# A change to a kernel

A Trainium2 kernel in raw Bass. Each change is traced through the code before it is run; then its result is given, and at the end why.

## The inputs

From the reference program:

~~~python
kernel_name = 'mk_prb_d1_jaxref_r8_7f3f34'
~~~

The reference program's inputs, by name, type and shape:

~~~text
L0_attn_X: float32 [8, 512, 128]
L0_attn_W_q: float32 [128, 128]
L0_attn_W_k: float32 [32, 128]
L0_attn_W_v: float32 [32, 128]
L0_attn_W_o: float32 [128, 128]
L0_ffn_centroids: float32 [8, 128]
L0_ffn_gamma: float32 [8, 128]
L0_ffn_beta: float32 [8, 128]
L0_ffn_W1: float32 [8, 512, 128]
L0_ffn_b1: float32 [8, 512]
L0_ffn_W2: float32 [8, 128, 512]
L0_ffn_b2: float32 [8, 128]
~~~

## The kernel

This version passes the check below. Parts that the changes do not touch are left out, as marked.

~~~python
from contextlib import ExitStack
import numpy as np
import concourse.bass as bass
from concourse import mybir
F32 = mybir.dt.float32
BF16 = mybir.dt.bfloat16
I32 = mybir.dt.int32
ALU = mybir.AluOpType
ACT = mybir.ActivationFunctionType
AX = mybir.AxisListType.X
P = 128
NB = 8
NI = 4
NK = NB * NI
S = 512
D = 128
NH = 16
NG = 4
NS = NB * NG
E = 8
F = 512
EPS = 1e-5
SCALE = 1.0 / float(np.sqrt(np.float32(8)))
NT = (NK * P + E * (P - 1)) // P
ROW = 1168
# ... lines 26 to 29 left out
XW = D + 4
C_TOK, C_RS = D, D + 1
NY = NK * P + NT * P
# ... lines 33 to 38 stand in the diff
       (0, [(0, 2, 0), (0, 0, 384)]), (1, [(0, 2, 0), (0, 0, 384)]),
       (0, [(1, 2, 0), (1, 0, 384)]), (1, [(1, 2, 0), (1, 0, 384)]),
       (0, [(0, 1, 0), (1, 1, 256)]), (1, [(0, 1, 0), (1, 1, 256)])]
MXC = [0, 1, 2, 3, 4, 6, 8, 10, 12, 14, 16]
SCU = [(1, [(0, 1, 0, 0)]), (0, [(0, 1, 0, 0)]), (1, [(1, 1, 0, 0)]), (0, [(1, 1, 0, 0)]),
# ... lines 44 to 47 left out
NU = 10
CUTS = [(4, 0), (8, 1), (8, 3), (10, 2)]
CUT = [0, 1, 3, 2]
LAST = 2
# ... lines 52 to 69 stand in the diff
        for j in range(NU):
            add(t["mx"], W * n + j // 2, (n, j))
            add(t["sc"], W * n + SO + j // 2, (n, j))
# ... lines 73 to 77 left out
        if b < NB - 1:
            add(t["od"], W * n + HO, n)
            if g == NG - 1:
                for kind, after in (("rc", 3), ("den", 6), ("dload", 9), ("mix", 12), ("wo", 13)):
                    add(t[kind], W * n + HO + after, b)
        else:
            add(t["Ot"], W * n + HO, n)
# ... lines 85 to 106 stand in the diff
    return t
def misc_uses(t, first, last):
    uses = []
    def use(kind, s, after, items):
        uses.extend((kind, i, s, s + after) for i in items)
    for s in range(first, last):
# ... lines 113 to 120 stand in the diff
        use("dn", s, 1, t["dn"].get(s, []))
        use("pv", s, OO - PO, [n for n, j in t["pv"].get(s, []) if j == 0])
        use("up", s, 1, t["up"].get(s, []))
        use("Ot", s, 1, t["Ot"].get(s, []))
# ... lines 125 to 133 stand in the diff
        held[m] = (out, (kind, i))
    return got
def tiles(t):
    cost = {"up": 4, "dn": 4, "in": 1, "wo": 4, "Ot": 2, "aT": 2}
    def load(s):
        return (sum(c * len(t[kind].get(s, [])) for kind, c in cost.items())
                + sum((4, 3, 2, 1)[j] for n, j in t["pv"].get(s, [])))
    def place(kind, item, s):
        while True:
            add(t[kind], s, item)
            if load(s) <= 8 and assign(misc_uses(t, s - 6, s + 6), False):
                return s
            t[kind][s].pop()
# ... lines 147 to 167 stand in the diff
        def ps(name, shape, dt=F32):
            return ctx.enter_context(nc.psum_tensor(name, shape, dt))
        def dram(name, shape, dt=F32):
            return nc.dram_tensor(name, shape, dt, kind="Internal").ap()
        def sem(name):
            return ctx.enter_context(nc.semaphore(name))
        xs_d = dram("xs_d", (NT * P, XW))
# ... lines 175 to 185 left out
        sinT = cst[:, K_SIN:K_SIN + 256].rearrange("p (i c) -> p i c", i=NI)
        wq = sb("wq", [P, P])
# ... lines 188 to 193 stand in the diff
        rt = sb("rt", [P, NI, 64])
        xnT = sb("xnT", [P, S])
        xrT = sb("xrT", [P, S])
# ... lines 197 to 200 left out
        Qop = sb("Qop", [P, 2, NH // 2, S], BF16)
        Kop = sb("Kop", [P, 2, NG, S], BF16)
        V = sb("V", [P, NK, NG, 32])
        PT = [sb(f"PT{i}", [P, NU * 512]) for i in range(2)]
        st1 = sb("st1", [P, NK, 6])
        mv1 = sb("mv1", [P, NK, 2])
        rs1, nb1, vr1 = (sb(n, [P, NK]) for n in ("rs1", "nb1", "vr1"))
        mx = sb("mx", [P, 2, 2, 2, NI])
        nm = sb("nm", [P, 2, 2, 2, 2, NI], BF16)
        mT = sb("mT", [32, 2, P], BF16)
        O = sb("O", [P, 2, S])
        den = sb("den", [P, S])
        rc = sb("rc", [P, 64])
# ... lines 214 to 220 stand in the diff
        h1 = sb("h1", [P, 2, 4, P])
        yt = sb("yt", [P, 2, D])
        sc = sb("sc", [P, NK, E])
# ... lines 224 to 231 left out
        posi = sb("posi", [P, NK], I32)
        widx = sb("widx", [P, NT], I32)
        MX = [ps(f"MX{i}", [P, 512]) for i in range(3)]
# ... lines 235 to 241 stand in the diff
        ld_m = [sem(f"ld_m{q}") for q in range(2)]
# ... lines 243 to 249 stand in the diff
        ld_yg = [sem(f"ld_yg{b}") for b in range(NB)]
        p_xrT, p_K, p_Q, p_V, p_xnT, p_rsc = (sem(n) for n in ("p_xrT", "p_K", "p_Q", "p_V", "p_xnT", "p_rsc"))
        p_mx, p_sc, p_mT, p_pv, p_wo = (sem(n) for n in ("p_mx", "p_sc", "p_mT", "p_pv", "p_wo"))
        p_Ot, p_aT, p_rt, p_xT, p_up, p_dn = (sem(n) for n in ("p_Ot", "p_aT", "p_rt", "p_xT", "p_up", "p_dn"))
        v_bn, v_ag, v_var, v_rcp, v_rs, v_n0 = (sem(n) for n in ("v_bn", "v_ag", "v_var", "v_rcp", "v_rs", "v_n0"))
        v_rope, v_v2, v_rs2 = (sem(n) for n in ("v_rope", "v_v2", "v_rs2"))
        v_kr, v_k2, v_qr, v_q2, v_V, v_sc = (sem(n) for n in ("v_kr", "v_k2", "v_qr", "v_q2", "v_V", "v_sc"))
        v_mx, v_nm, v_rc, v_attn, v_acc, v_rden, v_att = (sem(n) for n in (
            "v_mx", "v_nm", "v_rc", "v_attn", "v_acc", "v_rden", "v_att"))
        v_rt, v_smx, v_oh, v_alpha, v_tot, v_rtm, v_pos, v_widx = (sem(n) for n in (
            "v_rt", "v_smx", "v_oh", "v_alpha", "v_tot", "v_rtm", "v_pos", "v_widx"))
        v_hT, v_y, v_fin = (sem(n) for n in ("v_hT", "v_y", "v_fin"))
        a_sqrt, a_con, a_xrT, a_k0, a_k1, a_q0, a_q1 = (sem(n) for n in (
            "a_sqrt", "a_con", "a_xrT", "a_k0", "a_k1", "a_q0", "a_q1"))
        a_n, a_xnT, a_ex, a_mT, a_O = (sem(n) for n in ("a_n", "a_xnT", "a_ex", "a_mT", "a_O"))
# ... lines 265 to 286 stand in the diff
            return g_mask, 4 * n + CUT[j] + 1
        def loaded(b):
            return (ld_first, 192) if b == 0 else (ld_op[b % 2], 192 * ((b + 1) // 2))
        def acted(t):
            return 16 * (t // 2 + 1)
        def sync_program(e):
            def load_x(b):
                e.dma_start(X[:, NI * b:NI * b + NI, :], X_d[b].rearrange("(i p) d -> p i d", p=P)).then_inc(l_x[b], 16)
            def load_pad(u):
                for par in range(2):
                    e.dma_start(Kop[64 * par + ROWS:64 * par + ROWSM, u, :, :].bitcast(F32).rearrange("p g s -> p (g s)"),
                                pad_d).then_inc(l_pad[u], 16)
# ... lines 299 to 303 left out
            def first_part(a):
                for r, part in enumerate(QPART):
                    if part == a:
                        for o in (0, 64):
                            e.dma_start(Qop[o + 8 * r:o + 8 * r + 8, 0, :, :], qp[o:o + 64, a, :]).then_inc(ld_first, 16)
# ... lines 309 to 313 left out
            def operands(b, c):
                u, par = b % 2, c // 2
# ... lines 316 to 356 left out
            def load_tile(t):
                e.wait_ge(st_x, 16 * NK)
                if t >= 3:
                    e.wait_ge(p_xT, t - 2)
                    e.wait_ge(g_tid, t - 2)
# ... lines 362 to 367 stand in the diff
                load_x(b)
            e.dma_start(cst[:, K_EARLY:KW], cst_d[:, K_EARLY:KW]).then_inc(l_t, 16)
            store_k(0)
            e.wait_ge(a_q1, 1)
# ... lines 372 to 377 stand in the diff
                for b in at("K", s - 3):
                    store_k(b)
                for b in at("Q", s - 3):
# ... lines 381 to 410 left out
        def tensor_program(e):
# ... lines 412 to 422 left out
            def router(b):
                o = claim("rsc", b)
                e.wait_ge(a_xnT, b + 1)
                for i in range(NI):
                    t = e.matmul(o[:, i * E:i * E + E], xnT[:, i * P:i * P + P], cen[:, :], start=True, stop=True)
                t.then_inc(p_rsc, 1)
# ... lines 429 to 434 left out
            def project_k(b):
                o = claim("K", b)
                e.wait_ge(a_xrT, b + 1)
# ... lines 438 to 440 left out
            def project_q(b):
                o = claim("Q", b)
                e.wait_ge(a_xrT, b + 1)
                e.matmul(o[:, :], wq[:, :], xrT[:, :], start=True, stop=True).then_inc(p_Q, 1)
            def project_v(b):
                o = claim("V", b)
                e.wait_ge(a_xrT, b + 1)
                for i in range(NI):
                    t = e.matmul(o[:, i * 32:i * 32 + 32], xrT[:, i * P:i * P + P], wkv[:, 32:64], start=True, stop=True)
                t.then_inc(p_V, 1)
            def max_unit(n, j):
# ... lines 452 to 467 stand in the diff
                o = claim("mT", n)[:, :].bitcast(BF16)
                e.wait_ge(v_nm, 2 * n + 2)
# ... lines 470 to 473 left out
            def score_unit(n, j):
                b, g, u, q, k = n // NG, n % NG, n // NG % 2, n % 2, NU * n + j
                par, blocks = SCU[j]
# ... lines 477 to 490 stand in the diff
                b, g, q = n // NG, n % NG, n % 2
                e.wait_ge(*probs(n, j))
# ... lines 493 to 501 left out
            def product(b):
# ... lines 503 to 506 left out
                else:
                    e.wait_ge(a_aT, 1)
# ... lines 509 to 511 left out
            def turn_heads(n):
                q = n % 2
                o = claim("Ot", n)
                e.wait_ge(a_O, n + 1)
# ... lines 516 to 518 left out
            def turn_att():
                o = claim("aT", NB - 1)
                e.wait_ge(v_att, NG)
# ... lines 522 to 530 left out
            def tile_in(t):
                o = claim("xT", t)
# ... lines 533 to 539 stand in the diff
                    m = e.matmul(o[:, c * P:c * P + P], w[:, C_W1 + c * P:C_W1 + c * P + P], hT[:, t % 2, :],
# ... lines 541 to 562 stand in the diff
                    for n, j in units[i:i + 1]:
                        max_unit(n, j)
                    for n, j in scores[i:i + 1]:
                        score_unit(n, j)
                for b in at("wo", s):
                    product(b)
                for n in at("mT", s):
# ... lines 570 to 579 stand in the diff
                for b in at("xrT", s):
                    turn_r(b)
                for b in at("K", s):
# ... lines 583 to 597 left out
        def vector_program(e):
            def stats(b):
                e.wait_ge(l_x[b], 16)
                for k in range(NI * b, NI * b + NI):
                    e.bn_stats(st1[:, k, :], X[:, k, :]).then_inc(v_bn, 1)
# ... lines 603 to 614 stand in the diff
                                       op1=ALU.mult).then_inc(v_rs, 1)
            def norm0():
                for k in range(NI):
                    e.tensor_scalar(xh[:, k, 0:D], X[:, k, :], mv1[:, k, 0:1], rs1[:, k:k + 1], ALU.subtract,
                                    ALU.mult).then_inc(v_n0, 1)
            def rope0():
# ... lines 621 to 624 left out
                e.wait_ge(l_c, 16)
                e.tensor_tensor(lo, xe, cosT, ALU.mult).then_inc(v_rope, 1)
                e.tensor_tensor(rt[:, :, :], xo, sinT, ALU.mult).then_inc(v_rope, 1)
                e.wait_ge(v_rope, 2)
                e.tensor_tensor(lo, lo, rt[:, :, :], ALU.subtract).then_inc(v_rope, 1)
                e.tensor_tensor(hi, xe, sinT, ALU.mult).then_inc(v_rope, 1)
                e.wait_ge(v_rope, 3)
                e.tensor_tensor(rt[:, :, :], xo, cosT, ALU.mult).then_inc(v_rope, 1)
                e.wait_ge(v_rope, 5)
                e.tensor_tensor(hi, hi, rt[:, :, :], ALU.add).then_inc(v_rope, 1)
            def rest_k(b):
                e.wait_ge(a_k0, b + 1)
                if b >= 1:
                    e.wait_ge(v_k2, b)
                e.tensor_tensor(kr[:, :], bank("K", b)[:, 0:P], kp[:, 0, :], ALU.subtract).then_inc(v_kr, 1)
            def last_k(b):
                e.wait_ge(a_k1, b + 1)
                e.tensor_tensor(kp[:, 2, :], kr[:, :], kp[:, 1, :], ALU.subtract).then_inc(v_k2, 1)
            def rest_q(b):
                e.wait_ge(a_q0, b + 1)
                if b >= 1:
                    e.wait_ge(v_q2, b)
                e.tensor_tensor(qr[:, :], bank("Q", b)[:, :], qp[:, 0, :], ALU.subtract).then_inc(v_qr, 1)
            def last_q(b):
                e.wait_ge(a_q1, b + 1)
                e.tensor_tensor(qp[:, 2, :], qr[:, :], qp[:, 1, :], ALU.subtract).then_inc(v_q2, 1)
            def take_v(b):
# ... lines 652 to 654 left out
                e.tensor_copy(V[:, NI * b:NI * b + NI, :, 0:8],
                              bank("V", b)[:, 0:P].rearrange("p (i g d) -> p i g d", i=NI, g=NG)).then_inc(v_V, 1)
            def take_scores(b):
# ... lines 658 to 673 stand in the diff
                e.wait_ge(p_mx, k + 1)
                if j == 0 and n >= 2:
                    e.wait_ge(v_nm, 2 * n - 2)
                for r, i, c in blocks:
                    w = (i + 1) * P
                    o = MX[k % 3][:, c:c + w]
                    e.tensor_tensor_reduce(o, o, cst[:, K_MASK + S - w:K_MASK + S], 1.0, -3e38, ALU.add, ALU.max,
                                           mx[:, q, par, r, i:i + 1]).then_inc(v_mx, 1)
            def split_max(n):
# ... lines 683 to 686 left out
                e.tensor_scalar(nm[:, q, :, 0, :, :], mx[:, q, :, :, :], -1.0, None, ALU.mult).then_inc(v_nm, 1)
                e.wait_ge(v_nm, 2 * n + 1)
                e.scalar_tensor_tensor(out=nm[:, q, :, 1, :, :], in0=mx[:, q, :, :, :], scalar=-1.0,
                                       in1=nm[:, q, :, 0, :, :], op0=ALU.mult, op1=ALU.subtract).then_inc(v_nm, 1)
            def divide(n):
# ... lines 692 to 698 left out
                e.tensor_tensor(att[:, :, 32 * g:32 * g + 32].rearrange("p i (h d) -> p i h d", h=4), v[:, :, :, 0:8],
                                rden[:, :, :].unsqueeze(3).to_broadcast([P, NI, 4, 8]), ALU.mult).then_inc(v_att, 1)
            def mix(b):
# ... lines 702 to 704 left out
                e.tensor_tensor(attT[:, u, :], attT[:, u, :], den[:, :], ALU.mult).then_inc(v_attn, 1)
            def accumulate(b):
# ... lines 707 to 709 left out
                if b == NB - 1:
                    e.wait_ge(v_fin, NK)
                e.tensor_tensor(xv, bank("wo", b)[:, :], xv, ALU.add).then_inc(v_acc, 1)
            def blend(b):
# ... lines 714 to 716 left out
                e.wait_ge(g_res, b + 1)
                for k in range(NI * b, NI * b + NI):
# ... lines 719 to 733 stand in the diff
                e.tensor_tensor(yt[:, t % 2, :], bank("dn", t)[:, 0:D], w[:, C_B2:C_B2 + D], ALU.add).then_inc(v_y, 1)
            bc = lambda a: a.unsqueeze(2).to_broadcast([P, NK, E])
# ... lines 736 to 740 left out
            def route(i):
                if i == 0:
                    e.wait_ge(v_sc, NB)
                    e.tensor_reduce(smx[:, :], sc[:, :, :], AX, ALU.max).then_inc(v_smx, 1)
                    e.wait_ge(v_smx, 1)
                    e.tensor_tensor(eq[:, :, :], sc[:, :, :], bc(smx[:, :]), ALU.is_equal).then_inc(v_rt, 1)
# ... lines 747 to 781 left out
                elif i == 8:
                    e.wait_ge(v_rt, 18)
                    e.scalar_tensor_tensor(out=incl[:, :, :], in0=tst[:, :].unsqueeze(1).to_broadcast([P, NK, E]),
                                           scalar=float(P), in1=incl[:, :, :], op0=ALU.mult, op1=ALU.add).then_inc(v_rt, 1)
                    e.wait_ge(v_rt, 19)
                    e.tensor_tensor(incl[:, :, :], ranks, incl[:, :, :], ALU.add).then_inc(v_rtm, 1)
                elif i == 9:
                    e.wait_ge(v_rtm, 1)
                    e.tensor_tensor(incl[:, :, :], incl[:, :, :], oh[:, :, :], ALU.mult).then_inc(v_rt, 1)
                    e.wait_ge(v_rt, 20)
                    e.tensor_reduce(posf[:, :], incl[:, :, :], AX, ALU.add).then_inc(v_rt, 1)
                elif i == 10:
                    e.wait_ge(v_rt, 21)
                    e.tensor_copy(posi[:, :], posf[:, :]).then_inc(v_pos, 1)
                    e.tensor_tensor(cmpt[:, :, :], kc(K_T, NT).unsqueeze(2).to_broadcast([P, NT, E]),
                                    tend[:, :].unsqueeze(1).to_broadcast([P, NT, E]), ALU.is_ge).then_inc(v_rt, 1)
                elif i == 11:
# ... lines 799 to 801 left out
                    e.tensor_scalar(et[:, :], et[:, :], float(E - 1), float(P), ALU.min, ALU.mult).then_inc(v_rt, 1)
                    e.wait_ge(v_rt, 24)
# ... lines 804 to 828 stand in the diff
                for t in at("in", s):
                    take_tile(t)
                for t in at("dn", s - 1):
# ... lines 832 to 834 left out
                for b in at("Q", s - 1):
                    rest_q(b)
                for n, j in at("mx", s)[1:2]:
# ... lines 838 to 851 stand in the diff
                for n in at("Ot", s - 1):
                    divide(n)
                for i in at("route", s):
                    route(i)
                for b in at("den", s):
                    e.wait_ge(ld_rc, 16 * (b + 1))
                    e.reciprocal(rc[:, :], rc[:, :]).then_inc(v_rc, 1)
                for b in at("mix", s):
                    mix(b)
                if 0 <= s - LATE < NB:
                    blend(s - LATE)
# ... lines 863 to 870 stand in the diff
            def take_n(b):
# ... lines 872 to 874 left out
                e.activation(xnT[:, :], bank("xnT", b)[:, :], ACT.Copy).then_inc(a_xnT, 1)
            def take_r(b):
# ... lines 877 to 882 stand in the diff
                if b >= 1:
                    e.wait_ge(st_k, 64 * b)
                e.activation(kp[:, 0, :], bank("K", b)[:, 0:P], ACT.Copy).then_inc(a_k0, 1)
            def second_k(b):
                e.wait_ge(v_kr, b + 1)
                e.activation(kp[:, 1, :], kr[:, :], ACT.Copy).then_inc(a_k1, 1)
            def first_q(b):
                e.wait_ge(p_Q, b + 1)
                if b >= 1:
                    e.wait_ge(st_q, 32 * (b - 1))
                if b == 1:
                    e.wait_ge(*loaded(0))
                    e.wait_ge(ld_q0, 96)
                e.activation(qp[:, 0, :], bank("Q", b)[:, :], ACT.Copy).then_inc(a_q0, 1)
            def second_q(b):
                e.wait_ge(v_qr, b + 1)
                e.activation(qp[:, 1, :], qr[:, :], ACT.Copy).then_inc(a_q1, 1)
            def exp_unit(n, j):
# ... lines 901 to 904 left out
                e.activation(PT[q][:, SCO[j]:SCO[j] + 512], SC[k % 2][:, :], ACT.Exp, scale=SCALE).then_inc(a_ex, 1)
            def take_max(n):
# ... lines 907 to 910 left out
                e.activation(mT[:, q, :], bank("mT", n)[:, :].bitcast(BF16)[0:32, 0:P], ACT.Copy).then_inc(a_mT, 1)
            def max_rows(n):
                b, g, u, q = n // NG, n % NG, n // NG % 2, n % 2
                e.wait_ge(a_mT, n + 1)
# ... lines 915 to 921 stand in the diff
                q = n % 2
                e.wait_ge(p_pv, 4 * n + 4)
                if 2 <= n < NS - NG + 2:
                    e.wait_ge(st_o[q], 16 * (n // 2))
                elif n >= 2:
# ... lines 927 to 946 stand in the diff
            ko = Kop[:, 0, :, :].rearrange("p g t -> p (g t)")
            e.wait_ge(st_k, 64)
            for o in (0, 64):
# ... lines 950 to 966 stand in the diff
                    take_max(n)
                for b in at("xnT", s):
# ... lines 969 to 971 left out
                for n in at("mT", s):
                    max_rows(n)
                for t in at("up", s - 1):
# ... lines 975 to 980 stand in the diff
                    second_k(b)
                for b in at("Q", s):
# ... lines 983 to 985 left out
                for b in at("aT", s):
                    e.wait_ge(p_aT, 1)
                    e.wait_ge(p_wo, b - 1)
                    e.activation(attT[:, b % 2, :], bank("aT", b)[:, :], ACT.Copy).then_inc(a_aT, 1)
# ... lines 990 to 992 left out
        def gpsimd_program(e):
            def rope(b):
                v = xh[:, NI * b:NI * b + NI, 0:D].rearrange("p i (c two) -> p i c two", two=2)
                xe, xo = v[:, :, :, 0], v[:, :, :, 1]
                lo, hi = xr[:, NI * b:NI * b + NI, 0:64], xr[:, NI * b:NI * b + NI, 64:128]
                c = 6 * (b - 1)
                e.wait_ge(*normed(b))
                if b == 1:
                    e.wait_ge(v_rope, 6)
                else:
                    e.wait_ge(g_rope, c)
                e.tensor_tensor(lo, xe, cosT, ALU.mult).then_inc(g_rope, 1)
                e.tensor_tensor(rt[:, :, :], xo, sinT, ALU.mult).then_inc(g_rope, 1)
                e.wait_ge(g_rope, c + 2)
                e.tensor_tensor(lo, lo, rt[:, :, :], ALU.subtract).then_inc(g_rope, 1)
                e.tensor_tensor(hi, xe, sinT, ALU.mult).then_inc(g_rope, 1)
                e.wait_ge(g_rope, c + 3)
                e.tensor_tensor(rt[:, :, :], xo, cosT, ALU.mult).then_inc(g_rope, 1)
                e.wait_ge(g_rope, c + 5)
                e.tensor_tensor(hi, hi, rt[:, :, :], ALU.add).then_inc(g_rope, 1)
            def mask(n, units, j):
# ... lines 1014 to 1017 left out
                e.affine_select(out=blk, in_=blk, compare_op=ALU.is_ge, fill=0.0, base=0, pattern=[[0, 4], [1, P]],
                                channel_multiplier=-1).then_inc(g_mask, 1)
# ... lines 1020 to 1027 stand in the diff
                    e.wait_ge(zx, 16)
                    e.wait_ge(v_rs2, 1)
                    e.wait_ge(g_clr, 3)
                e.indirect_dma_start(out=xs_d, out_offset=bass.IndirectOffsetOnAxis(ap=posi[:, k:k + 1], axis=0),
                                     in_=xh[:, k, :], in_offset=None).then_inc(st_x, 16)
            def norm_tile(t):
# ... lines 1034 to 1038 left out
                e.tensor_scalar(x[:, 0:D], x[:, 0:D], x[:, C_RS:C_RS + 1], None, ALU.mult).then_inc(g_xt, 1)
            def residual(b):
                x = X[:, NI * b:NI * b + NI, :]
                e.wait_ge(*normed(b))
                e.tensor_tensor(x, x, xh[:, NI * b:NI * b + NI, 0:D], ALU.add).then_inc(g_res, 1)
            def tile_out(t):
                e.wait_ge(v_y, t + 1)
# ... lines 1046 to 1053 stand in the diff
            e.tensor_copy(xh[:, :, C_TOK], cst[:, K_TOK:K_TOK + NK]).then_inc(g_clr, 1)
            e.wait_ge(a_q0, 1)
            for r, part in enumerate(QPART):
# ... lines 1057 to 1064 stand in the diff
                        if j + 1 == units:
                            mask(n, units, keys)
                for t in at("xn", s):
# ... lines 1068 to 1084 left out
def kernel(**inputs):
# ... lines 1086 to 1108 left out
    cst[:, K_J:K_J + 32] = np.arange(32) * P
    cst[:, K_T:K_T + NT] = np.arange(NT)
    cst[:, K_P] = p
# ... lines 1112 to 1117 stand in the diff
        "X": a["attn_X"],
        "wq": a["attn_W_q"].reshape(NH // 2, 2, 8, D).transpose(3, 1, 2, 0).reshape(D, P),
        "wkv": np.concatenate([a["attn_W_k"].reshape(NG, 8, D).transpose(2, 1, 0).reshape(D, 32),
# ... lines 1121 to 1126 stand in the diff
        "blank": blank,
    }
    arrays = {"in_" + k: np.ascontiguousarray(v) for k, v in arrays.items()}
# ... lines 1130 to 1135 left out
~~~

## The check

Each version is built for the chip and then run in the instruction-level simulator with its race detector on. The run must end, and the outputs must be finite and agree with the reference within bounds. A version can fail by a data race, a semaphore race, a deadlock, NaN or inf, wrong values, a read of memory that it has not written, or a refusal by the build. The simulator fills memory that was never written with NaN and refuses most reads of bytes that still belong to an earlier tile. The race detector takes semaphore waits and drains, with what follows from them, as order. Queue order serves between TensorE's matmuls and transposes, except in the row-tile case below; on another engine it does not order a compute instruction's write after an earlier compute instruction's read, whatever the distance. It also counts as data races, when nothing orders them, two engines on one PSUM bank and 32-partition quadrant, reads included; two matmuls from different row tiles of one tiling mode into one bank and quadrant; and two Pool instructions in which different Q7 cores both read or both write the same 16 partitions, the cores being counted from each operand's start partition. A wait on an engine's compute instruction covers its earlier compute instructions. Most reads of SBUF or PSUM bytes last written under another tensor's name are refused, padding included.

## Change 1, to the kernel above

~~~diff
--- before.py
+++ after.py
@@ -33,6 +33,7 @@
 QRUNS = [(0, 3), (24, 2), (40, 1)]
 KRUNS = [(0, 0, 3), (24, 1, 2), (40, 2, 1)]
 QPART = [0, 1, 2, 0, 1, 0]
+KPART = [0, 0, 0, 1, 1, 2]
 ROWS = 48
 ROWSM = 50
 MXU = [(0, [(0, 3, 0)]), (1, [(0, 3, 0)]), (0, [(1, 3, 0)]), (1, [(1, 3, 0)]),
@@ -52,18 +53,24 @@
 W = 5
 SO, PO, OO, HO = 10, 15, 18, 19
 VO = [0, 1, 2, 1]
-ROUTE = 8
-TILES = 38
+ROUTE = 12
+NORM = {1: 1, 2: 2, 3: 4, 4: 5, 5: 7, 6: 8, 7: 9}
+ROPE = {1: 1, 2: 4, 3: 7, 4: 10, 5: 13, 6: 16, 7: 19}
+SCAT = 22
+TILES = 50
 END = W * NS + 11
 LATE = END + 12
 LAST_S = LATE + 12
+BLANK = 5
+INV = {1: (0, 1), 2: (1, 3), 3: (3, 5), 4: (5, NB)}
+INVERTED = {b: i for i, (b0, b1) in INV.items() for b in range(b0, b1)}
 def prob(h, j):
     o = 4096 + 512 * (h % 2) + 256 * (h // 2) if j == 2 else (2048 if j else 0) + 512 * h + (384 if j == 3 else 0)
     return o, S - j * P
 def add(table, s, item):
     table.setdefault(s, []).append(item)
 def plan():
-    t = {k: {} for k in ("norm rope xnT rsc xrT K Q V ops resid route weights scatter load xn in up dn out mx split sc mT "
+    t = {k: {} for k in ("stats var inv norm fill rope xnT rsc xrT K Q V ops resid route weights scatter load xn in up dn out mx split sc mT "
                          "pv O od rc den dload mix wo Ot aT").split()}
     for n in range(NS):
         b, g = n // NG, n % NG
@@ -85,22 +92,32 @@
             if g == NG - 1:
                 add(t["aT"], W * n + HO + 2, b)
                 add(t["wo"], W * n + HO + 3, b)
-    for b in range(4, NB):
-        add(t["rope"], 3 * (b - 4), b)
+    for b in range(3, NB):
+        add(t["stats"], b - 3, b)
+    for i, s in ((3, 1), (4, 4), (5, 7)):
+        add(t["var"], s, i)
+        add(t["inv"], s + 2, i)
+    add(t["inv"], 0, 2)
     for b in range(1, NB):
-        add(t["xnT"], b - 1, b)
-        add(t["rsc"], b, b)
-        for kind, after in (("xrT", 1), ("K", 2), ("Q", 3), ("V", 4)):
-            add(t[kind], W * (b - 1) + after, b)
+        add(t["norm"], NORM[b], b)
+        add(t["rope"], ROPE[b], b)
+        add(t["xnT"], NORM[b] + 1, b)
+        add(t["rsc"], NORM[b] + 2, b)
+        for kind, after in (("xrT", 3), ("K", 4), ("V", 4), ("Q", 5)):
+            add(t[kind], ROPE[b] + after, b)
         for c in range(4):
-            add(t["ops"], 10 + c if b == 1 else W * (4 * b - 5) + 15 + 2 * c, (b, c))
+            add(t["ops"], 12 + c if b == 1 else W * (4 * b - 5) + 15 + 2 * c, (b, c))
+    for s in range(SO):
+        for i in range(3 if s < 2 else 2):
+            add(t["fill"], s, i)
     for i in range(12):
         add(t["route"], ROUTE + i // 3, i)
+    for i in range(4):
+        add(t["weights"], ROUTE + 5, i)
     for i in range(3):
-        add(t["weights"], ROUTE + 5, i)
         add(t["load"], TILES - 3, i)
     for k in range(NK):
-        add(t["scatter"], ROUTE + 5 + k * 5 // 8, k)
+        add(t["scatter"], SCAT + k * 5 // 6, k)
     for b in range(NB):
         add(t["resid"], 4 * W * b + 26, b)
     tiles(t)
@@ -113,8 +130,8 @@
         use("wo", s, 1, t["wo"].get(s, []))
         use("mT", s, 0, t["mT"].get(s, []))
         use("xT", s, 0, t["in"].get(s, []))
+        use("rsc", s, 0, t["rsc"].get(s, []))
         use("xnT", s, 0, t["xnT"].get(s, []))
-        use("rsc", s, 0, t["rsc"].get(s, []))
         use("rt", s, 2, [0 for i in t["route"].get(s, []) if i == 3])
         for kind, after in (("xrT", 0), ("K", 1), ("Q", 1), ("V", 0)):
             use(kind, s, after, t[kind].get(s, []))
@@ -125,9 +142,9 @@
         use("aT", s, 0, t["aT"].get(s, []))
     return uses
 def assign(uses, patient):
-    held, got = [(-9, None)] * 3, {}
+    held, got = [(-9, None)] * 4, {}
     for kind, i, s, out in uses:
-        m = min(range(3), key=lambda m: held[m][0])
+        m = min(range(4 if out < SO - 1 else 3), key=lambda m: held[m][0])
         if held[m][0] >= s and not patient:
             return None
         got[kind, i] = (m, held[m][1])
@@ -147,21 +164,24 @@
             s += 1
     pace = (END - TILES) / NT
     turn, up, dn = TILES - 1, TILES - 2, TILES - 2
+    out = [TILES - 9] * 4
     for i in range(NT + 1):
         if i < NT:
-            turn = place("in", i, max(turn + 1, TILES + int(pace * i)))
+            turn = place("in", i, max(turn + 1, TILES + int(pace * i), out[i] + 5))
             add(t["xn"], turn - 2, i)
         if i > 0:
             dn = place("dn", i - 1, up + 3)
             add(t["out"], dn + 2, i - 1)
+            out.append(dn + 2)
         if i < NT:
             up = place("up", i, max(turn + 1, up + 2))
 PLAN = plan()
 FIRST = [(kind, 0, -1, -1) for kind in ("xrT", "K", "Q", "V", "xnT", "rsc")]
 PLACE = assign(FIRST + misc_uses(PLAN, 0, LAST_S), True)
+LENT = [use for use, (m, before) in PLACE.items() if m == 3][-1]
 def at(kind, section):
     return PLAN[kind].get(section, [])
-def build(nc, X_d, wq_d, wkv_d, wo_d, cen_d, tab_d, cst_d, pad_d, blank_d, out_d):
+def build(nc, X_d, wq_d, wkv_d, wo_d, cen_d, w0_d, tab_d, cst_d, pad_d, blank_d, out_d):
     with ExitStack() as ctx:
         def sb(name, shape, dt=F32):
             return ctx.enter_context(nc.sbuf_tensor(name, shape, dt))
@@ -188,6 +208,9 @@
         wkv = sb("wkv", [P, 64])
         wo = sb("wo", [P, P])
         cen = sb("cen", [P, E])
+        w0 = sb("w0", [P, 3 * P + 4])
+        KQ0 = sb("KQ0", [P, 3, S], BF16)
+        warm = sb("warm", [P, S], BF16)
         X = sb("X", [P, NK, D])
         xh = sb("xh", [P, NK, XW])
         xr = sb("xr", [P, NK, D])
@@ -214,7 +237,7 @@
         att = sb("att", [P, NI, D])
         rden = sb("rden", [P, NI, 4])
         attT = sb("attT", [P, 2, S])
-        wt = [sb(f"wt{i}", [P, ROW])[:, :] for i in range(3)]
+        wt = [sb(f"wt{i}", [P, ROW])[:, :] for i in range(4)]
         xt = [sb(f"xt{i}", [P, XW])[:, :] for i in range(3)]
         tid = sb("tid", [P, 4], I32)
         hT = sb("hT", [P, 2, P])
@@ -235,7 +258,9 @@
         SC = [ps(f"SC{i}", [P, 512]) for i in range(2)]
         MI = [ps(f"MI{i}", [P, 512]) for i in range(3)]
         l_x = [sem(f"l_x{b}") for b in range(NB)]
-        l_c, l_t, l_w, zx = sem("l_c"), sem("l_t"), sem("l_w"), sem("zx")
+        l_c, l_t, l_w, l_w0, zx = sem("l_c"), sem("l_t"), sem("l_w"), sem("l_w0"), sem("zx")
+        l_pad0 = sem("l_padk")
+        v_warm, p_f, a_t, v_r, a_u, v_o = (sem(n) for n in ("v_warm", "p_f", "a_t", "v_r", "a_u", "v_o"))
         g_clr, ld_q0, ld_first = sem("g_clr"), sem("ld_q0"), sem("ld_first")
         l_pad = [sem(f"l_pad{u}") for u in range(2)]
         ld_op = [sem(f"ld_op{u}") for u in range(2)]
@@ -243,7 +268,7 @@
         ld_att = [sem(f"ld_att{u}") for u in range(2)]
         ld_rc, ld_den, st_rd, st_k, st_q = sem("ld_rc"), sem("ld_den"), sem("st_rd"), sem("st_k"), sem("st_q")
         st_o = [sem(f"st_o{q}") for q in range(2)]
-        ld_wt = [sem(f"ld_wt{i}") for i in range(3)]
+        ld_wt = [sem(f"ld_wt{i}") for i in range(4)]
         ld_xt = [sem(f"ld_xt{i}") for i in range(3)]
         st_y = [sem(f"st_y{i}") for i in range(2)]
         st_x, st_out = sem("st_x"), sem("st_out")
@@ -265,22 +290,31 @@
         a_al, a_h, a_aT = (sem(n) for n in ("a_al", "a_h", "a_aT"))
         g_rope, g_mask, g_res, g_xt, g_tid = (sem(n) for n in ("g_rope", "g_mask", "g_res", "g_xt", "g_tid"))
         def bank(kind, i):
-            return MI[PLACE[kind, i][0]]
+            m = PLACE[kind, i][0]
+            return SC[1] if m == 3 else MI[m]
         def emptied(kind, i):
             before = PLACE[kind, i][1]
-            if before is None:
-                return None
-            was, j = before
+            return None if before is None else read_out(*before)
+        def read_out(was, j):
             if was in ("up",):
                 return a_h, 4 * j + 4
+            if was in ("aT",):
+                return a_aT, 1
             if was in ("Ot",):
                 return v_att, j - (NS - NG) + 1
             return {"xrT": a_xrT, "K": v_kr, "Q": v_qr, "V": v_V, "xnT": a_xnT, "rsc": v_sc, "wo": v_acc, "mT": a_mT,
-                    "rt": v_rtm, "xT": v_hT, "dn": v_y, "pv": a_O, "aT": a_aT}[was], j + 1
+                    "rt": v_rtm, "xT": v_hT, "dn": v_y, "pv": a_O}[was], j + 1
         def normed(b):
             return (v_n0, 4) if b == 0 else (a_n, 4 * b)
         def roped(b):
             return (v_rope, 6) if b == 0 else (g_rope, 6 * b)
+        scratch = PT[1][:, 0:3 * S].rearrange("p (a s) -> p a s", a=3)
+        halves = PT[1][:, 3 * S:6 * S].bitcast(BF16).rearrange("p (k a s) -> p k a s", k=2, a=3)
+        def keys(n, half, t0, t1):
+            return KQ0[half, 0, t0:t1] if n == 0 else Kop[half, n // NG % 2, n % NG, t0:t1]
+        def queries(n, half, r, m, t0, t1):
+            return KQ0[half, 1 + r:1 + r + m, t0:t1] if n == 0 else Qop[half, n // NG % 2, 2 * (n % NG) + r:
+                                                                        2 * (n % NG) + r + m, t0:t1]
         def scored(b, g):
             return NU * (NG * b + g) + NU
         def probs(n, j):
@@ -362,6 +396,7 @@
                 e.dma_start(xt[t % 3], xs_d[t * P:t * P + P, :]).then_inc(ld_xt[t % 3], 16)
             load_x(0)
             e.dma_start(cst[:, 0:K_EARLY], cst_d[:, 0:K_EARLY]).then_inc(l_c, 16)
+            e.dma_start(w0[:, :], w0_d).then_inc(l_w0, 16)
             for t, s in ((wkv, wkv_d), (wq, wq_d), (cen, cen_d), (wo, wo_d)):
                 e.dma_start(t[:, :], s).then_inc(l_w, 16)
             for b in range(1, NB):
@@ -372,6 +407,10 @@
             first_part(1)
             e.wait_ge(v_q2, 1)
             first_part(2)
+            e.wait_ge(v_o, 1)
+            for par in range(2):
+                e.dma_start(KQ0[64 * par + ROWS:64 * par + ROWSM, 0, :].bitcast(F32),
+                            pad_d[:, 0:S // 2]).then_inc(l_pad0, 16)
             load_pad(0)
             load_pad(1)
             for s in range(LATE):
@@ -452,16 +491,19 @@
                 b, g, u, k = n // NG, n % NG, n // NG % 2, NU * n + j
                 par, blocks = MXU[j]
                 half = slice(64 * par, 64 * par + ROWS)
-                if g == 0 and j == 0:
+                if n == 0 and j in (0, 2):
+                    e.wait_ge(v_o, 2 + j // 2)
+                if n == 1 and j == 0:
+                    e.wait_ge(*loaded(0))
+                    e.wait_ge(ld_q0, 96)
+                if b >= 1 and g == 0 and j == 0:
                     e.wait_ge(*loaded(b))
-                    if b == 0:
-                        e.wait_ge(ld_q0, 96)
                 if k >= 3:
                     e.wait_ge(v_mx, 16 * ((k - 3) // NU) + MXC[(k - 3) % NU + 1])
                 for r, i, o in blocks:
                     w = (i + 1) * P
-                    t = e.matmul(MX[k % 3][:, o:o + w], Qop[half, u, 2 * g + r, i * P:i * P + P], Kop[half, u, g, 0:w],
-                                 start=True, stop=True)
+                    t = e.matmul(MX[k % 3][:, o:o + w], queries(n, half, r, 1, i * P, i * P + P)[:, 0, :],
+                                 keys(n, half, 0, w), start=True, stop=True)
                 t.then_inc(p_mx, 1)
             def turn_max(n):
                 q = n % 2
@@ -477,14 +519,18 @@
                 half = slice(64 * par, 64 * par + ROWSM)
                 if j == 0:
                     e.wait_ge(ld_m[q], 32 * (n // 2 + 1))
-                    if g == 0 and b < 2:
+                    if n == 0:
+                        e.wait_ge(l_pad0, 32)
+                    if n == 1 or n == NG:
                         e.wait_ge(l_pad[u], 32)
                 if k >= 2:
                     e.wait_ge(a_ex, k - 1)
+                if k == 1:
+                    e.wait_ge(*read_out(*LENT))
                 for r, m, i, o in blocks:
                     w = S - i * P
                     t = e.matmul(SC[k % 2][:, o:o + m * w].rearrange("p (h s) -> p h s", s=w),
-                                 Kop[half, u, g, i * P:i * P + P], Qop[half, u, 2 * g + r:2 * g + r + m, i * P:S],
+                                 keys(n, half, i * P, i * P + P), queries(n, half, r, m, i * P, S),
                                  start=True, stop=True)
                 t.then_inc(p_sc, 1)
             def value_unit(n, j):
@@ -533,7 +579,7 @@
                 e.wait_ge(g_xt, t + 1)
                 e.transpose(o[:, 0:P], xt[t % 3][:, 0:D], idf).then_inc(p_xT, 1)
             def tile_up(t):
-                w = wt[t % 3]
+                w = wt[t % 4]
                 o = claim("up", t)
                 e.wait_ge(v_hT, t + 1)
                 for c in range(4):
@@ -541,22 +587,36 @@
                                  start=True, stop=True)
                 m.then_inc(p_up, 1)
             def tile_down(t):
-                w = wt[t % 3]
+                w = wt[t % 4]
                 o = claim("dn", t)
                 e.wait_ge(a_h, 4 * t + 4)
                 for c in range(4):
                     m = e.matmul(o[:, 0:D], h1[:, t % 2, c, :], w[:, C_W2 + c * P:C_W2 + c * P + P], start=(c == 0),
                                  stop=(c == 3))
                 m.then_inc(p_dn, 1)
+            def first_operands(x):
+                if x == 0:
+                    e.wait_ge(l_w0, 16)
+                    e.wait_ge(a_xrT, 1)
+                e.matmul(MX[x][:, :], w0[:, x * P:x * P + P], xrT[:, :], start=True, stop=True).then_inc(p_f, 1)
+            def busy(m):
+                for i in range(m):
+                    e.matmul(SC[0][:, :], warm[:, 0:P], warm[:, :], start=True, stop=True)
+            e.wait_ge(v_warm, 1)
+            busy(24)
             e.wait_ge(l_c, 16)
             turn_r(0)
+            first_operands(0)
+            first_operands(1)
             e.wait_ge(l_w, 64)
             project_k(0)
+            first_operands(2)
             project_q(0)
             project_v(0)
             turn_n(0)
             router(0)
             for s in range(LAST_S):
+                busy(len(at("fill", s)))
                 units = at("mx", s)
                 scores = at("sc", s)
                 for i in range(2):
@@ -570,10 +630,10 @@
                     turn_max(n)
                 for t in at("in", s):
                     tile_in(t)
+                for b in at("rsc", s):
+                    router(b)
                 for b in at("xnT", s):
                     turn_n(b)
-                for b in at("rsc", s):
-                    router(b)
                 for i in at("route", s):
                     if i == 3:
                         counts()
@@ -603,12 +663,27 @@
                 e.wait_ge(v_bn, NI * b + NI)
                 for k in range(NI * b, NI * b + NI):
                     e.bn_aggr(mv1[:, k, :], st1[:, k, :]).then_inc(v_ag, 1)
-            def invert(b0, b1, i):
+            def variance(i):
+                if i < 5:
+                    b0, b1 = INV[i]
+                    ks = slice(NI * b0, NI * b1)
+                    e.wait_ge(v_ag, NI * b1)
+                    e.tensor_scalar(rs1[:, ks], mv1[:, ks, 1], EPS, None, ALU.add).then_inc(v_var, 1)
+                else:
+                    e.wait_ge(v_rs, 4)
+                    e.tensor_tensor(vr1[:, :], rs1[:, :], rs1[:, :], ALU.mult).then_inc(v_v2, 1)
+                    e.wait_ge(v_v2, 1)
+                    e.tensor_tensor(vr1[:, :], vr1[:, :], mv1[:, :, 1], ALU.mult).then_inc(v_v2, 1)
+                    e.wait_ge(v_v2, 2)
+                    e.tensor_scalar(xh[:, :, C_RS], vr1[:, :], EPS, None, ALU.add).then_inc(v_var, 1)
+            def invert(i):
+                e.wait_ge(a_sqrt, i)
+                if i == 5:
+                    e.reciprocal(xh[:, :, C_RS], xh[:, :, C_RS]).then_inc(v_rs2, 1)
+                    return
+                b0, b1 = INV[i]
                 ks = slice(NI * b0, NI * b1)
                 r = rs1[:, ks]
-                e.wait_ge(v_ag, NI * b1)
-                e.tensor_scalar(r, mv1[:, ks, 1], EPS, None, ALU.add).then_inc(v_var, 1)
-                e.wait_ge(a_sqrt, i)
                 e.reciprocal(r, r).then_inc(v_rcp, 1)
                 e.wait_ge(v_rcp, i)
                 e.scalar_tensor_tensor(out=nb1[:, ks], in0=mv1[:, ks, 0], scalar=-1.0, in1=r, op0=ALU.mult,
@@ -658,16 +733,16 @@
                 e.wait_ge(p_rsc, b + 1)
                 e.tensor_copy(sc[:, NI * b:NI * b + NI, :],
                               bank("rsc", b)[:, 0:NI * E].rearrange("p (i c) -> p i c", i=NI)).then_inc(v_sc, 1)
-            def invert2():
-                r = xh[:, :, C_RS]
-                e.wait_ge(v_rs, 2)
-                e.tensor_tensor(vr1[:, :], rs1[:, :], rs1[:, :], ALU.mult).then_inc(v_v2, 1)
-                e.wait_ge(v_v2, 1)
-                e.tensor_tensor(vr1[:, :], vr1[:, :], mv1[:, :, 1], ALU.mult).then_inc(v_v2, 1)
-                e.wait_ge(v_v2, 2)
-                e.tensor_scalar(r, vr1[:, :], EPS, None, ALU.add).then_inc(v_var, 1)
-                e.wait_ge(a_sqrt, 3)
-                e.reciprocal(r, r).then_inc(v_rs2, 1)
+            def first_rest(x):
+                m = w0[:, 3 * P + (2 if x else 0):3 * P + (3 if x else 1)]
+                e.wait_ge(a_t, x + 1)
+                e.scalar_tensor_tensor(out=scratch[:, x, :], in0=halves[:, 0, x, :], scalar=m, in1=MX[x][:, :],
+                                       op0=ALU.mult, op1=ALU.add).then_inc(v_r, 1)
+            def first_part(x):
+                m = w0[:, 3 * P + (3 if x else 1):3 * P + (4 if x else 2)]
+                e.wait_ge(a_u, x + 1)
+                e.scalar_tensor_tensor(out=KQ0[:, x, :], in0=halves[:, 1, x, :], scalar=m, in1=scratch[:, x, :],
+                                       op0=ALU.mult, op1=ALU.add).then_inc(v_o, 1)
             def max_unit(n, j):
                 q, k = n % 2, NU * n + j
                 par, blocks = MXU[j]
@@ -719,15 +794,15 @@
                     e.scalar_tensor_tensor(out=X[:, k, :], in0=xh[:, k, 0:D], scalar=alpha[:, k:k + 1], in1=X[:, k, :],
                                            op0=ALU.mult, op1=ALU.add).then_inc(v_fin, 1)
             def take_tile(t):
-                w = wt[t % 3]
+                w = wt[t % 4]
                 e.wait_ge(p_xT, t + 1)
-                e.wait_ge(ld_wt[t % 3], 16 * (t // 3 + 1))
+                e.wait_ge(ld_wt[t % 4], 16 * (t // 4 + 1))
                 if t >= 2:
                     e.wait_ge(p_up, t - 1)
                 e.tensor_scalar(hT[:, t % 2, :], bank("xT", t)[:, 0:P], w[:, C_G:C_G + 1], w[:, C_B:C_B + 1], ALU.mult,
                                 ALU.add).then_inc(v_hT, 1)
             def take_y(t):
-                w = wt[t % 3]
+                w = wt[t % 4]
                 e.wait_ge(p_dn, t + 1)
                 if t >= 2:
                     e.wait_ge(st_y[t % 2], acted(t - 2))
@@ -804,25 +879,29 @@
                     e.tensor_scalar(et[:, :], et[:, :], kc(K_P, 1), None, ALU.add).then_inc(v_rt, 1)
                     e.wait_ge(v_rt, 25)
                     e.tensor_copy(widx[:, :], et[:, :]).then_inc(v_widx, 1)
+            e.memset(warm[:, :], 1.0).then_inc(v_warm, 1)
             stats(0)
-            invert(0, 1, 1)
+            variance(1)
+            invert(1)
             norm0()
             rope0()
             stats(1)
+            e.wait_ge(l_w0, 16)
+            first_rest(0)
+            first_rest(1)
+            rest_k(0)
+            first_part(0)
+            first_part(1)
+            last_k(0)
+            first_rest(2)
+            rest_q(0)
+            first_part(2)
+            last_q(0)
+            e.wait_ge(l_t, 16)
             stats(2)
-            rest_k(0)
-            last_k(0)
-            stats(3)
-            rest_q(0)
-            last_q(0)
-            stats(4)
+            variance(2)
             take_v(0)
             take_scores(0)
-            for b in range(5, NB):
-                stats(b)
-            invert(1, NB, 2)
-            invert2()
-            e.wait_ge(l_t, 16)
             for s in range(LAST_S):
                 for n, j in at("mx", s)[0:1]:
                     max_unit(n, j)
@@ -838,14 +917,20 @@
                     max_unit(n, j)
                 for n in at("split", s):
                     split_max(n)
+                for i in at("inv", s):
+                    invert(i)
+                for b in at("stats", s):
+                    stats(b)
+                for i in at("var", s):
+                    variance(i)
                 for b in at("K", s - 2):
                     last_k(b)
                 for b in at("Q", s - 2):
                     last_q(b)
+                for b in at("rsc", s):
+                    take_scores(b)
                 for b in at("V", s):
                     take_v(b)
-                for b in at("rsc", s):
-                    take_scores(b)
                 for b in at("wo", s - 1):
                     if b < NB - 1:
                         accumulate(b)
@@ -863,8 +948,7 @@
             accumulate(NB - 1)
         def scalar_program(e):
             def norm(b):
-                if b == 1:
-                    e.wait_ge(v_rs, 2)
+                e.wait_ge(v_rs, INVERTED[b])
                 for k in range(NI * b, NI * b + NI):
                     e.activation(xh[:, k, 0:D], X[:, k, :], ACT.Identity, bias=nb1[:, k:k + 1],
                                  scale=rs1[:, k:k + 1]).then_inc(a_n, 1)
@@ -877,6 +961,7 @@
                 e.wait_ge(p_xrT, b + 1)
                 if b >= 1:
                     e.wait_ge(p_V, b)
+                    e.wait_ge(p_Q, b)
                 e.activation(xrT[:, :], bank("xrT", b)[:, :], ACT.Copy).then_inc(a_xrT, 1)
             def first_k(b):
                 e.wait_ge(p_K, b + 1)
@@ -915,7 +1000,7 @@
                 if b >= 2:
                     e.wait_ge(p_sc, scored(b - 2, g))
                 for par in range(2):
-                    rows = Qop[64 * par + ROWS:64 * par + ROWSM, u, 2 * g:2 * g + 2, :]
+                    rows = queries(n, slice(64 * par + ROWS, 64 * par + ROWSM), 0, 2, 0, S)
                     e.dma_start(rows.rearrange("p r (i s) -> p (r i) s", s=P),
                                 mT[16 * par:16 * par + 16, q, :]).then_inc(ld_m[q], 16)
             def take_heads(n):
@@ -927,20 +1012,38 @@
                     e.wait_ge(p_Ot, n - 2 - (NS - NG) + 1)
                 e.activation(O[:, q, :], bank("pv", n)[:, :], ACT.Copy).then_inc(a_O, 1)
             def relu(t):
-                w = wt[t % 3]
+                w = wt[t % 4]
                 e.wait_ge(p_up, t + 1)
                 if t >= 2:
                     e.wait_ge(p_dn, t - 1)
                 for c in range(4):
                     e.activation(h1[:, t % 2, c, :], bank("up", t)[:, c * P:c * P + P], ACT.Relu,
                                  bias=w[:, C_B1 + c:C_B1 + c + 1]).then_inc(a_h, 1)
-            e.wait_ge(v_var, 1)
-            e.activation(rs1[:, 0:NI], rs1[:, 0:NI], ACT.Sqrt).then_inc(a_sqrt, 1)
+            def root(i):
+                e.wait_ge(v_var, i)
+                if i < 5:
+                    ks = slice(NI * INV[i][0], NI * INV[i][1])
+                    e.activation(rs1[:, ks], rs1[:, ks], ACT.Sqrt).then_inc(a_sqrt, 1)
+                else:
+                    e.activation(xh[:, :, C_RS], xh[:, :, C_RS], ACT.Sqrt).then_inc(a_sqrt, 1)
+            def first_round(x):
+                e.wait_ge(p_f, x + 1)
+                e.activation(halves[:, 0, x, :], MX[x][:, :], ACT.Copy).then_inc(a_t, 1)
+            def second_round(x):
+                e.wait_ge(v_r, x + 1)
+                e.activation(halves[:, 1, x, :], scratch[:, x, :], ACT.Copy).then_inc(a_u, 1)
+            root(1)
             e.wait_ge(l_c, 16)
             take_r(0)
+            first_round(0)
+            first_round(1)
             first_k(0)
+            second_round(0)
+            second_round(1)
             second_k(0)
+            first_round(2)
             first_q(0)
+            second_round(2)
             second_q(0)
             take_n(0)
             k0 = kd[0].rearrange("a (d g) t -> a d (g t)", d=8)
@@ -950,17 +1053,15 @@
                 for r, a, m in KRUNS:
                     e.dma_start(ko[o + r:o + r + 8 * m, :],
                                 k0[a].unsqueeze(0).to_broadcast([m, 8, 4 * S])).then_inc(ld_first, 16)
-            e.wait_ge(v_var, 2)
-            e.activation(rs1[:, NI:NK], rs1[:, NI:NK], ACT.Sqrt).then_inc(a_sqrt, 1)
-            for b in range(1, NB):
-                norm(b)
-            e.wait_ge(v_var, 3)
-            e.activation(xh[:, :, C_RS], xh[:, :, C_RS], ACT.Sqrt).then_inc(a_sqrt, 1)
+            root(2)
             e.wait_ge(l_t, 16)
             for t, k in ((idb, K_ID), (trib, K_TRI), (oneb, K_ONE)):
                 e.activation(t[:, :], cst[:, k:k + P], ACT.Copy).then_inc(a_con, 1)
-            e.dma_start(xs_d, blank_d).then_inc(zx, 16)
             for s in range(LAST_S):
+                for i in at("var", s):
+                    root(i)
+                if s == BLANK:
+                    e.dma_start(xs_d, blank_d).then_inc(zx, 16)
                 for n, j in at("sc", s):
                     exp_unit(n, j)
                 for n in at("mT", s):
@@ -975,6 +1076,8 @@
                     relu(t)
                 for n in at("O", s):
                     take_heads(n)
+                for b in at("norm", s):
+                    norm(b)
                 for b in at("K", s):
                     first_k(b)
                 for b in at("K", s - 1):
@@ -1020,8 +1123,8 @@
             def weights(t):
                 if t == 0:
                     e.wait_ge(v_widx, 1)
-                e.indirect_dma_start(out=wt[t % 3], out_offset=None, in_=tab_d, in_offset=bass.IndirectOffsetOnAxis(
-                    ap=widx[:, t:t + 1], axis=0)).then_inc(ld_wt[t % 3], 16)
+                e.indirect_dma_start(out=wt[t % 4], out_offset=None, in_=tab_d, in_offset=bass.IndirectOffsetOnAxis(
+                    ap=widx[:, t:t + 1], axis=0)).then_inc(ld_wt[t % 4], 16)
             def scatter(k):
                 if k == 0:
                     e.wait_ge(v_pos, 1)
@@ -1046,8 +1149,8 @@
                 e.wait_ge(g_tid, t + 1)
                 e.indirect_dma_start(out=ys_d, out_offset=bass.IndirectOffsetOnAxis(ap=tid[:, t % 4:t % 4 + 1], axis=0),
                                      in_=yt[:, t % 2, :], in_offset=None).then_inc(st_y[t % 2], 16)
-                if t + 3 < NT:
-                    weights(t + 3)
+                if t + 4 < NT:
+                    weights(t + 4)
             e.memset(V[:, :, :, :], 1.0).then_inc(g_clr, 1)
             e.memset(xh[:, :, D + 2:D + 4], 0.0).then_inc(g_clr, 1)
             e.wait_ge(l_t, 16)
@@ -1057,8 +1160,6 @@
                 if part == 0:
                     for o in (0, 64):
                         e.dma_start(Qop[o + 8 * r:o + 8 * r + 8, 0, :, :], qp[o:o + 64, 0, :]).then_inc(ld_q0, 16)
-            for b in range(1, 4):
-                rope(b)
             for s in range(LAST_S):
                 for n, j in at("sc", s):
                     for units, keys in CUTS:
@@ -1112,6 +1213,15 @@
     cst[:, K_TOK:K_TOK + NK] = np.arange(NK)[None, :] * P + p[:, None]
     pad = np.zeros((2, 1024), f32)
     pad.view(np.uint32)[:] = 0x3F803F80
+    w0 = np.zeros((P, 3 * P + 4), f32)
+    for o in (0, 64):
+        for i, (qpart, kpart) in enumerate(zip(QPART, KPART)):
+            rows = slice(o + 8 * i, o + 8 * i + 8)
+            w0[:, rows] = a["attn_W_k"][0:8].T
+            for r in range(2):
+                h = 2 * r + o // 64
+                w0[:, P + r * P + rows.start:P + r * P + rows.stop] = a["attn_W_q"][8 * h:8 * h + 8].T
+            w0[rows, 3 * P:3 * P + 4] = [-(kpart > 0), -(kpart > 1), -(qpart > 0), -(qpart > 1)]
     blank = np.zeros((NT * P, XW), f32)
     blank[:, C_TOK] = NK * P + np.arange(NT * P)
     arrays = {
@@ -1121,6 +1231,7 @@
                                a["attn_W_v"].T], axis=1),
         "wo": a["attn_W_o"].T,
         "cen": a["ffn_centroids"].T,
+        "w0": w0,
         "tab": tab.reshape(E * P, ROW),
         "cst": cst,
         "pad": pad,
~~~

### Trace

1. The hunks in order.
- Constants: `KPART`, a later route, new `NORM`/`ROPE`/`SCAT`/`BLANK`/`INV`, `TILES = 50`.
- `plan`: statistics, roots, norms, ropes and projections spread over sections, plus `fill`. `misc_uses` puts rsc before xnT.
- `assign`: a fourth bank, `SC[1]`, for early uses. `tiles`: start bounded by `out[i] + 5`. `LENT` added.
- New buffers `w0`, `KQ0`, `warm`, a fourth `wt`; new semaphores `l_w0`, `l_padk`, `v_warm`, `p_f`, `a_t`, `v_r`, `a_u`, `v_o`, a fourth `ld_wt`.
- `bank`/`read_out`, and views `scratch`/`halves` in `PT[1]`.
- Sync: `w0` and pad loads. Tensor: `first_operands`, `busy`, n = 0 operands from `KQ0`. Vector: `variance`, `invert`, `first_rest`, `first_part`. Scalar: `root`, rounds, norm in sections, `p_Q` wait. Pool: four weight slots, ropes only in sections. Host: `w0`.

2. Values in `KQ0`: does the masked split give the parts of the old path? `first_rest` forms x + m·bf16(x), with m = −1 where the part is above 0. `first_part` adds m·bf16(r), with m = −1 where the part is above 1, and rounds to bf16. Part 0 gives bf16(x), part 1 bf16(x−p0), part 2 the second remainder. Mask columns are 0,1 for keys and 2,3 for queries, as `w0` fills them. `KRUNS` covers rows 0–23, 24–39 and 40–47, which is `KPART`. `wq` puts head 2·hh+par at index hh, so `h = 2 * r + o // 64` fits group 0. Values agree.

3. Who writes rows 48–49 and 112–113? `w0` columns there are zero, so `first_part` writes zeros in all three slots. The key pad follows `e.wait_ge(v_o, 1)`, and score n = 0 waits `l_pad0` for 32 (two DMAs of 16). Pad shape: 512 bf16 seen as 256 F32 against `pad_d[:, 0:S // 2]`, also 256. The query rows come from `max_rows(0)`, behind a_mT, p_mT, v_nm, v_mx, p_mx and hence v_o; `ld_m` guards their read. For n = 1 the waits on `loaded(0)`, `ld_q0` and `l_pad[0]` are present; n = 4 takes `l_pad[1]`.

4. MX banks. PE writes MX[0..2] and signals p_f 1..3; ACT reads after p_f, DVE after a_t. Two readers at once on one bank would be a collision per the Trainium skill's PSUM page, but `e.wait_ge(a_t, x + 1)` orders each pair. Max unit j = 0 waits v_o ≥ 2, after both rests on DVE, so MX[0] and MX[1] are free and KQ0 slots 0 and 1 written. j = 2 waits v_o ≥ 3, covering MX[2] and slot 2.

5. Scratch in `PT[1]`: 1536 floats, then 1536 floats as 3072 bf16 = 2·3·512, below 5120. Each `first_part` read of `scratch` follows a_u, itself after v_r. `exp_unit` for n = 1 overwrites it after p_sc, and PE had passed v_o ≥ 3. Closed.

6. Prelude cycle? ACT: rounds 0,1, first_k, second rounds 0,1, second_k, round 2, first_q, second round 2, second_q. DVE: rests 0,1, rest_k, parts 0,1, last_k, rest 2, rest_q, part 2, last_q. PE: operands 0,1, K, operands 2, Q, V. Each wait points to an earlier item of the other list; `second_k` needs v_kr, issued before DVE waits a_u. No cycle.

7. The lent bank. FIRST takes banks 0,1,2,3 for xrT,K,Q,V; ties then put xnT and rsc on 0, each claim waiting for the previous reader. A use needs `out < 9`, so nothing in section 9 or later takes SC[1]. Score k = 1 at section 10 waits on the last user's readout; previous claims chain behind it. `busy` writes SC[0] only, in the prelude and in sections 0–9, before score k = 0 on the same queue. SC[1] is therefore clean.

8. Statistics. Prelude `variance(2)` needs v_ag 12: stats 0, 1, 2 give 12. Section 1: stats(4), then variance(3), v_ag 20. Section 4: stats(7), then variance(4), 32. Section 7: variance(5) waits v_rs 4, inverted in section 6. Inverts 2,3,4,5 run at 0,3,6,9 with a_sqrt counts from ACT prelude,1,4,7. Can `root(5)` at the head of ACT section 7 block DVE? Before variance(5), DVE runs `rest_q(1)`, needing a_q0 from ACT section 6. No cycle. Norms 1–2 wait v_rs 2, 3–4 wait 3, 5–7 wait 4, each inverted a section or more earlier.

9. Projections. V now precedes Q in PE order, so p_V alone no longer protects xrT; `e.wait_ge(p_Q, b)` adds it. K comes before V. Store reuse: first_k(2) in ACT section 8 waits st_k 128; last_k(1) is DVE section 7 and store_k(1) sync section 8. first_q(2) in section 9 waits st_q 32, with last_q(1) in section 8.
rsc before xnT: rsc(1) and xnT(2) share section 3, rsc(3) and xnT(4) section 6; the router therefore precedes the next turn. Router code and claims follow the same order.

10. Patient banks in the crowded sections: could a claim need a bank whose reader lies behind it? Around 13–18: rt holds 13–15, K(4) 14–15, V(4) 14, Q(4) 15–16, pv(0) 15–18. Claims at 15 meet at worst outs of 15: v_rtm comes from route item 8 in section 14, v_kr from DVE section 15 before its second max unit. At 19 a tie on pv waits a_O, whose value units ended in PE section 17. A middle trip at 20–24 likewise finds a bank with out ≤ s.

11. Scatter and tiles. rsc(7) is section 11, route starts at 12, widx comes at 15, weights at 17. Scatter runs 22 to 22+155//6 = 47. Rope(7) at 19 makes Pool wait a_n 28, so every xh row is normalised before the first scatter; zx and v_rs2 are waited at k = 0. `load` at 47 waits st_x, and xn(0) is at 48 or later. `weights(t + 4)` follows v_y t+1, after W2 and b2 of slot t%4 are read; `take_tile` waits 16·(t//4+1). `out[i]` has i+3 entries when read at i ≥ 1: in range. NT = 39, pace 3.10, against a bound of about 11/4 = 2.75 sections per tile, so the last `in` lands near 168–175 and its `out` about seven later, near LATE = 183. The exact placement cannot be formed fully by hand; `place` catches up by `int(pace * i)`.

12. Space: growth is 4672+1552+3072+1024 = 10320 bytes. The printed tensors, with `qp`, `kp`, `qr` and `kr`, come to roughly 192,000 bytes; constants and routing buffers are left out, so the full total cannot be formed. About 20 KB remains for them under 208 KiB, where their visible uses suggest near 14 KB. Operands are legal: `first_rest` reads one PSUM tensor, and KQ0 is an SBUF bf16 output.

13. Weighing: no fault follows from the printed lines. The riskiest new access is PE's score unit k = 1 into the lent SC[1], closed by `e.wait_ge(*read_out(*LENT))`; next is KQ0, closed by the v_o waits. The residual doubt is tile placement near LATE and unprinted space. Forecast: the version passes.

Verdict before the run: it passes the check (chance of passing: 77 in 100).

### Result

The version deadlocked.

~~~text
DeadlockException: Deadlock detected!
simulate(): machine quiescent with 5 timeline(s) still parked — deadlock:
  Core 0: DVE waits for PE, PE waits for DVE.
  Core 0: DVE is stuck at I-5630 (EventSemaphore, just before kernel.py:809): p_dn (Sem173) is 38 and must be >= 39. PE I-3957 (Matmult, kernel.py:594) would add 1, but comes 4 instructions after I-3953, where PE is stuck.
  Core 0: PE is stuck at I-3953 (EventSemaphore, just before kernel.py:594): v_acc (Sem193) is 7 and must be >= 8. DVE I-5690 (TensorTensor, kernel.py:787) would add 1, but comes 43 instructions after I-5630, where DVE is stuck.
  Core 0: PL is stuck at I-8034 (EventSemaphore, just before kernel.py:1150): v_y (Sem205) is 38 and must be >= 39. DVE I-5631 (TensorTensor, kernel.py:809) would add 1, but comes 1 instruction after I-5630, where DVE is stuck.
  Core 0: SP is stuck at I-528 (EventSemaphore, just before kernel.py:440): st_y0 (Sem145) is 304 and must be >= 320. PL I-8037 (DMACopy, kernel.py:1150) would add 16, but comes 2 instructions after I-8034, where PL is stuck.
  Core 0: ACT is stuck at I-8044 (EventSemaphore, just after kernel.py:1020): barrier_Pool_Activation_PE_DVE_SP_release (Sem97) is 0 and must be >= 1. PL I-8053 (EventSemaphore) would add 4, but comes 6 instructions after I-8034, where PL is stuck.
~~~

## Trying a fix

PE waits for `v_acc` 8 before the first matmul of `tile_down`(38): `claim("dn", 38)` got the bank of `("wo", 7)`. DVE waits in `take_y(38)` for `p_dn` 39, while `accumulate(NB - 1)`, the eighth `v_acc`, follows its whole section loop and also needs all of `v_fin`. `wo` 7 stands in section 5 * 31 + 19 + 3 = 177, and `use("wo", s, 1, ...)` calls its bank free after 178, which holds only for b < NB - 1. Both plans start the last tile at 167 nominally; the added bound `out[i] + 5` in `place("in", ...)` is the likely push of `dn` 38 past 178. The plan must keep this bank until the real reader. Correcting the lifetime in `misc_uses` serves both placement and assignment; accumulating earlier would race the blends on `X`. No other printed lifetime has this slip.

~~~diff
--- before.py
+++ after.py
@@ -128,5 +128,5 @@
         uses.extend((kind, i, s, s + after) for i in items)
     for s in range(first, last):
-        use("wo", s, 1, t["wo"].get(s, []))
+        use("wo", s, LAST_S - s if NB - 1 in t["wo"].get(s, []) else 1, t["wo"].get(s, []))
         use("mT", s, 0, t["mT"].get(s, []))
         use("xT", s, 0, t["in"].get(s, []))
~~~

From section 177 the bank of `wo` 7 ends at `LAST_S`, so `min` prefers the two others, whose readers all run inside the loop. Those two suffice for one `up` beside one `dn`. The risk is that `place` slides the last tile: `dn` 38 must stay at 182 or earlier, or `blend(0)` in section 183 would precede `take_y(38)`. A slide of more than a section is unlikely. No buffer grows; a later fault may still be hidden. Chance of passing: 82 in 100.

The patched version passed the check.

The pass confirms that keeping the bank of `wo` 7 to `LAST_S` ends the deadlock; the patched version was not run on a chip. It cures the fault and gives up only that bank's reuse in the tail. That the bound `out[i] + 5` pushed `dn` 38 is untested. "would race the blends on `X`" is too strong: it guesses at left-out lines, and a wait could order them, so moving `accumulate(NB - 1)` may be another place to mend; that was not tried.

## Why change 1 failed

The rule comes from the code: a claim must not wait on a reader that itself comes after the claimant's result. The kernel before the change has the same lifetime line; likely its tile placement put no claim behind the last product. A chip would hang too: these are ordinary semaphore waits that nothing can satisfy, which the Trainium skill's page on hangs lists as a cause.

The trace in hindsight. Step 10 went wrong by scope. It asked whether a claim could need a bank "whose reader lies behind it", but tried only sections 13–24 and never the tail.

Step 11 placed the last `in` at 168–175 and its `out` "about seven later", which puts dn 38 at about 173–180. That reaches past the declared end of the last `wo`, yet the step left the placement open. Step 13 named it only as "residual doubt".

It was assumed that every end of use in `misc_uses` matches the section of the real reader. The printed `if b < NB - 1:` before `accumulate(b)`, set beside the final `accumulate(NB - 1)`, was the place to test that.

The trace named no second fault. Its space doubt in step 12 did not stop the build, and the patched version passed with the same buffers.

To carry over. When a change moves work in a kernel whose bank plan is computed, compare each declared last use with the place where the reader is really issued, special last iterations included. Then look for a claim in the tail that waits on a reader issued after the loop.
